# A change to a kernel

A Trainium2 kernel in raw Bass. Each change is traced through the code before it is run; then its result is given, and at the end why.

## The inputs

From the reference program:

~~~python
kernel_name = 'mk_recurrent_d1_jaxref_r4_57a778'
~~~

The reference program's inputs, by name, type and shape:

~~~text
L0_attn_x: float32 [16, 512, 256]
L0_attn_ln0_w: float32 [256]
L0_attn_ln0_b: float32 [256]
L0_attn_ln1_w: float32 [256]
L0_attn_ln1_b: float32 [256]
L0_attn_ln2_w: float32 [256]
L0_attn_ln2_b: float32 [256]
L0_attn_time_decay: float32 [256]
L0_attn_time_first: float32 [256]
L0_attn_tmk: float32 [256]
L0_attn_tmv: float32 [256]
L0_attn_tmr: float32 [256]
L0_attn_Wk: float32 [256, 256]
L0_attn_Wv: float32 [256, 256]
L0_attn_Wr: float32 [256, 256]
L0_attn_Wo: float32 [256, 256]
L0_attn_cmk: float32 [256]
L0_attn_cmr: float32 [256]
L0_attn_Wfk: float32 [1024, 256]
L0_attn_Wfr: float32 [256, 256]
L0_attn_Wfv: float32 [256, 1024]
L0_ffn_Wg: float32 [256, 8]
L0_ffn_W1: float32 [8, 256, 512]
L0_ffn_W2: float32 [8, 512, 256]
~~~

## The kernel

This version passes the check below. Parts that the changes do not touch are left out, as marked.

~~~python
from contextlib import ExitStack
import concourse.bass as bass
from concourse import mybir
F32 = mybir.dt.float32
I32 = mybir.dt.int32
F32R = mybir.dt.float32r
ALU = mybir.AluOpType
ACT = mybir.ActivationFunctionType
AX_X = mybir.AxisListType.X
ds = bass.ds
P = 128
ROUTER_ROUNDS = 3
BIT_ROUND = 4
SELECT_ROUND = BIT_ROUND + 7
# ... lines 15 to 21 stand in the diff
        self.eng, self.sem, self.per_run, self.run, self.waited = eng, sem, per_run, run, waited
        self.k = 0
    def then(self, ins):
        ins.then_inc(self.sem, 1)
        self.k += 1
        return self.k
    def wait(self, k=None):
        self.eng.wait_ge(self.sem, self.run * self.per_run + (self.k if k is None else k))
        if not isinstance(self.run, int):
            self.eng.sem_inc(self.waited)
    def end(self):
        assert self.k == self.per_run, (self.k, self.per_run)
def rwkv_times_moe(nc, x, xT, vec, ln0_w, ln0_b, WkT, WvT, WrT, WoT, WfkT, WfrT, WfvT, Wg, W1, W2,
                   consts, tile_iota, token_ids, pad_rows, sorted_list, xs_rows, out):
    T, C = x.shape
    SEQ = 512
    NB = T // SEQ
    CH = C // P
    J = SEQ // P
# ... lines 41 to 43 left out
    E, _, F = W1.shape
# ... lines 45 to 47 left out
    NT = sorted_list.shape[0] // P
    NCH = NTILE // J
    LT = NTILE // (NB - LIST_ROUND)
    assert CH == 2 and J == 4 and E * NCH == P and NT >= NTILE + E - 1 and NT % RING == 0
    assert NB == 4 * (ROUTER_ROUNDS + 1) and BIT_ROUND == ROUTER_ROUNDS + 1 and NTILE % LT == 0
    with ExitStack() as ctx:
# ... lines 54 to 57 left out
        s_ring = sb("s_ring", [P, 4 * J * C])
# ... lines 59 to 63 left out
        w0_bc = sb("w0_bc", [P, C])
        b0_bc = sb("b0_bc", [P, C])
# ... lines 66 to 77 left out
        mv1 = sb("mv1", [P, J, 2])
# ... lines 79 to 84 left out
        mix_hi, mix_lo = (sb(n, [P, CH, SEQ], F32R) for n in ("mix_hi", "mix_lo"))
# ... lines 86 to 89 left out
        def part(n):
            at[0] += n
            assert at[0] <= ARENA
            return arena[:, at[0] - n:at[0]]
        first_dead = at[0]
        mixA = part(3 * CH * SEQ).rearrange("p (m c t) -> p m c t", m=3, c=CH)
        kvs = part(3 * CH * SEQ).rearrange("p (m c t) -> p m c t", m=3, c=CH)
        E1 = part(CH * SEQ).rearrange("p (c t) -> p c t", c=CH)
        E2 = part(CH * SEQ).rearrange("p (c t) -> p c t", c=CH)
# ... lines 99 to 112 stand in the diff
        wk, wv, wr, wo, wfr = (part(CH * C).rearrange("p (k n) -> p k n", k=CH) for _ in range(5))
        wfk = kf2.rearrange("p h t -> p (h t)")[:, 0:CH * HID].rearrange("p (k n) -> p k n", k=CH)
        wfv = part(HC * C).rearrange("p (k n) -> p k n", k=HC)
        DESK = 10240
        desk = sb("desk", [P, DESK])
        xa = [desk[:, i * 1024:(i + 1) * 1024].rearrange("p (j c) -> p j c", j=J) for i in range(2)]
        xta = [desk[:, 2048 + i * 1024:3072 + i * 1024].rearrange("p (k t) -> p k t", k=CH) for i in range(2)]
        ra = 4096
# ... lines 121 to 126 left out
        logits, probs, work, pexp, selT, oneT, win, mask8 = (routing() for _ in range(8))
# ... lines 128 to 145 left out
        rows = ring(2 * C, RING)
        xn_t = ring(C, 2)
        xnT = [a.rearrange("p (k t) -> p k t", k=CH) for a in ring(C, 2)]
        w1_t = [a.rearrange("p (k f) -> p k f", k=CH) for a in ring(CH * F, 2)]
        hT_t = [a.rearrange("p (f t) -> p f t", f=FK) for a in ring(F, 2)]
        th_t = ring(C, 2)
        out_t = ring(C, RING)
        list_sb = sb("list_sb", [P, NT, 4], I32)
        row_idx = [sb(f"row_idx{i}", [P, 1], I32) for i in range(RING)]
        s_idx = sb("s_idx", [P, RING], I32)
        out_idx = [sb(f"out_idx{i}", [P, 1], I32) for i in range(RING)]
        info_t = [sb(f"info_t{i}", [P, 4]) for i in range(RING)]
        psT = ctx.enter_context(nc.psum_tensor("psT", [P, 2, 512], F32))
        psM = ctx.enter_context(nc.psum_tensor("psM", [P, 3, 512], F32))
        psKV = ctx.enter_context(nc.psum_tensor("psKV", [P, 2, 512], F32))
        psR = ctx.enter_context(nc.psum_tensor("psR", [P, 512], F32))
        names = """waited params_in ident_in consts_in xa_in0 xa_in1 xta_in0 xta_in1 weights_in proj_w_in wg_in halved
# ... lines 163 to 169 stand in the diff
        kf_done relu_done sq_done fr_done sigf_done kv_done s_done s_mult rstd1_step rstd2_step
        rows_zeroed idx_ready s_idx_ready info_ready xn_done turned mlp_in_ready h_done gelu_done y_done tanh_done
        combine_step combined""".split()
        names += [f"{n}{i}" for n in ("gathered", "s_gathered") for i in range(RING)] + [f"rows_out{i}" for i in range(RING)]
        S = {n: sem(n) for n in names}
        def tile_row(b):
            return s_ring[:, ds((b & 3) * (J * C), J * C)]
        def wait_run(eng, s, value):
# ... lines 178 to 183 stand in the diff
        y_ps = [psM[:, 2, 0:C], psR[:, 0:C]]
        def steps(eng, step, first=-3):
            for t in range(first, RING):
                step(t, t % RING, t // RING)
            with eng.Fori(1, NT // RING - 1) as g:
                for i in range(RING):
                    step(RING * g + i, i, g)
            for t in range(NT - RING, NT):
# ... lines 192 to 194 left out
        def _(sp):
            def load_tokens(n):
                if n >= 2:
                    sp.wait_ge(S["a_stats"], n - 1)
                sp.dma_start(xa[n % 2], xrows[:, n * J:(n + 1) * J, :]).then_inc(S[f"xa_in{n % 2}"], 16)
            def load_channels(n):
                if n >= 2:
                    sp.wait_ge(S["logits_done"], n - 1)
                sp.dma_start(xta[n % 2], xT_k[:, :, n * SEQ:(n + 1) * SEQ]).then_inc(S[f"xta_in{n % 2}"], 16)
            def load_weights(ready, *pairs):
                for w_sb, w_dram in pairs:
                    sp.dma_start(w_sb, w_dram.rearrange("(k p) n -> p k n", p=P)).then_inc(S[ready], 16)
            def load_x(b):
                sp.dma_start(x_in, xrows[:, ds(b * J, J), :]).then_inc(S["x_in"], 16)
            def copy_x(b):
                sp.dma_start(xs_store[:, ds(b * J, J), 0:C], xrows[:, ds(b * J, J), :]).then_inc(S["x_out"], 16)
            def x_free(b):
                wait_run(sp, S["embedded"], b)
            def store_s(b):
                wait_run(sp, S["s_done"], b + 1)
                sp.dma_start(xs_store[:, ds(b * J, J), C:2 * C],
                             tile_row(b).rearrange("p (j c) -> p j c", j=J)).then_inc(S["s_out"], 16)
            load_tokens(0)
            sp.dma_start(x_in, xrows[:, 0:J, :]).then_inc(S["x_in"], 16)
            load_tokens(1)
            sp.dma_start(cst[:], consts[:, 0:5 * P].rearrange("p (i q) -> p i q", i=5)).then_inc(S["ident_in"], 16)
            sp.dma_start(wg_sb.rearrange("p (k e) -> p k e", k=CH),
                         Wg.rearrange("(k p) e -> p k e", p=P)).then_inc(S["wg_in"], 16)
            sp.dma_start(vecs[:], vec.rearrange("(c p) n -> p c n", p=P)).then_inc(S["params_in"], 16)
            sp.dma_start(w0_bc[:], ln0_w.partition_broadcast(P)).then_inc(S["params_in"], 16)
            sp.dma_start(b0_bc[:], ln0_b.partition_broadcast(P)).then_inc(S["params_in"], 16)
# ... lines 226 to 231 left out
            load_weights("weights_in", (wo, WoT), (wfv, WfvT), (wfk, WfkT), (wfr, WfrT))
            sp.dma_start(erev, consts[:, 5 * P:5 * P + E]).then_inc(S["consts_in"], 16)
            sp.dma_start(iota_sb[0:1, :], tile_iota).then_inc(S["consts_in"], 16)
            sp.dma_start(ids_sb, token_ids).then_inc(S["consts_in"], 16)
            sp.dma_start(sorted_list, pad_rows).then_inc(S["pads_out"], 16)
            x_free(1)
            load_x(1)
            for n in (4, 5):
# ... lines 240 to 260 stand in the diff
                             W2[e].rearrange("(k p) f -> p k f", p=P)).then_inc(S["w2_in"], 16)
            store_s(NB - 3)
            for b in range(NB - 5, NB):
                copy_x(b)
            sp.wait_ge(S["list_scattered"], 16 * NTILE)
            sp.dma_start(list_sb[:].rearrange("p n w -> p (n w)"),
                         sorted_list.rearrange("(p n) w -> p (n w)", p=P)).then_inc(S["list_in"], 16)
            sp.wait_ge(S["att_done"], CH * NB)
            for e in range(E):
                sp.dma_start(w1_sb.rearrange("p (e k f) -> p e k f", e=E, k=CH)[:, e],
                             W1[e].rearrange("(k p) f -> p k f", p=P)).then_inc(S["w1_in"], 16)
            store_s(NB - 2)
            store_s(NB - 1)
        @block.gpsimd
        def _(pool):
            pool.memset(minus_half[:], -0.5).then_inc(S["pool_const"], 1)
            pool.wait_ge(S["pool_const"], 1)
            mv = mvA.rearrange("p (n s) -> p n s", s=2)
            sv = small.rearrange("p (k n) -> p k n", n=NTILE)
            def norm_scales(g, first, last):
                st = Steps(pool, S["pow_ready"], 8, g, S["waited"])
                n = slice(first * J, (last + 1) * J)
                mean, var, half = mv[:, n, 0], mv[:, n, 1], minus_half[:, n]
# ... lines 284 to 303 left out
            def add_to_list(b, half):
                wait_run(pool, S["list_cur"], b - (LIST_ROUND - 1))
                if isinstance(b, int) and b == LIST_ROUND:
# ... lines 307 to 309 left out
                                            info_cur[:, j, :], None).then_inc(S["list_scattered"], 16)
            def rstd(b, stats, mv, lnw, cf, step, ready):
                st = Steps(pool, S[step], 2, b, S["waited"])
                wait_run(pool, S[stats], b + 1)
                pool.tensor_scalar(lnw[:, 0], mv[:, :, 1], EPS, 1.0, ALU.add, ALU.mult)
                st.then(pool.tensor_scalar(lnw[:, 1], mv[:, :, 0], -1.0, 0.0, ALU.mult, ALU.add))
                st.wait()
                st.then(pool.tensor_tensor(cf[:, 0], lnw[:, 0], minus_half[:, 0:J], ALU.pow))
# ... lines 318 to 323 stand in the diff
                rstd(b, "ln2_stats", mv2, lnw2, cf2, "rstd2_step", "cf2_ready")
            def zero_rows():
                pool.wait_ge(S["att_done"], CH * NB)
# ... lines 327 to 342 stand in the diff
            for b in range(ROUTER_ROUNDS):
                round_(b)
                norm_scales(b + 2, 4 * b + 4, 4 * b + 7)
# ... lines 346 to 354 stand in the diff
                                        bass.IndirectOffsetOnAxis(row_idx[i][:, 0:1], axis=0),
                                        bounds_check=T - 1, oob_is_err=False).then_inc(S[f"gathered{i}"], 16)
            def gather_s(t):
                pool.wait_ge(S["s_idx_ready"], 1)
                pool.indirect_dma_start(rows[t][:, C:2 * C], None, xs_rows.rearrange("t (h c) -> (t h) c", h=2),
                                        bass.IndirectOffsetOnAxis(s_idx[:, t:t + 1], axis=0),
                                        bounds_check=2 * T - 1, oob_is_err=False).then_inc(S[f"s_gathered{t}"], 16)
            def scatter(t, i):
# ... lines 363 to 367 left out
            for t in range(RING):
                gather(t, t, slice(0, C), x[:, :])
            pool.wait_ge(S["x_out"], 16 * NB)
            pool.wait_ge(S["s_out"], 16 * NB)
            for t in range(RING):
                gather_s(t)
            with pool.Fori(0, NT // RING - 1) as g:
# ... lines 375 to 382 left out
        def _(act):
            act.wait_ge(S["params_in"], 48)
            act.activation(wneg[:], vecs[:, :, V["decay"]], ACT.Exp).then_inc(S["decay_exp"], 1)
            def norm0(b):
                wait_run(act, S["fetched"], b + 1)
                wait_run(act, S["x_in"], 16 * b + 16)
                for j in range(J):
                    ins = act.activation(x_in[:, j], x_in[:, j], ACT.Identity,
                                         scale=stats_cur[:, j, 0:1], bias=stats_cur[:, j, 1:2])
                ins.then_inc(S["x0_ready"], 1)
            def norm(b, cf, cf_ready, ready):
                wait_run(act, S[cf_ready], b + 1)
                xs = tile_row(b)
                for j in range(J):
                    ins = act.activation(hn[:, j], xs[:, j * C:(j + 1) * C], ACT.Identity,
                                         scale=cf[:, 0, j:j + 1], bias=cf[:, 1, j:j + 1])
                ins.then_inc(S[ready], 1)
            def affine(b, tr_done, w, bias, ready):
                wait_run(act, S[tr_done], b + 1)
                for c in range(CH):
                    act.activation(hT[:, c, 1:SEQ + 1], psT[:, c, :], ACT.Identity,
                                   scale=vecs[:, c, V[w]:V[w] + 1], bias=vecs[:, c, V[bias]:V[bias] + 1]
                                   ).then_inc(S[ready], 1)
            def norm1(b):
                if not (isinstance(b, int) and b < 2):
                    wait_run(act, S["tr2_done"], b - 1)
                norm(b, cf1, "cf1_ready", "hn1_ready")
            def affine1(b):
                if not (isinstance(b, int) and b < 2):
                    wait_run(act, S["mixr2_done"], b - 1)
                affine(b, "tr1_done", "ln1_w", "ln1_b", "h1_ready")
            def norm2(b):
                if not (isinstance(b, int) and b == NB - 1):
                    wait_run(act, S["tr1_done"], b + 2)
                norm(b, cf2, "cf2_ready", "hn2_ready")
            def affine2(b):
                if not (isinstance(b, int) and b == NB - 1):
                    wait_run(act, S["mix1_done"], 2 * b + 4)
                    wait_run(act, S["mixr1_done"], b + 2)
# ... lines 422 to 432 left out
            def exponents(b, c):
                wait_run(act, S["pre_done"], b * CH + (c + 1))
                act.activation(E2[:, c], qb[c], ACT.Relu, bias=wneg[:, c:c + 1]).then_inc(S["relu2_done"], 1)
            def exps(b):
                act.activation(E1, E1, ACT.Exp).then_inc(S["exp_done"], 1)
                wait_run(act, S["relu2_done"], b * CH + CH)
                act.activation(E2, E2, ACT.Exp, scale=-1.0).then_inc(S["exp_done"], 1)
            def logs(b):
                for c in range(CH):
                    wait_run(act, S["state_done"], b * CH + (c + 1))
                    act.activation(lb[c][:, 1:SEQ + 1], lb[c][:, 1:SEQ + 1], ACT.Ln).then_inc(S["log_done"], 1)
            def shares(b):
                for c in range(CH):
                    wait_run(act, S["gap_done"], b * CH + (c + 1))
                    act.activation(E1[:, c], qb[c], ACT.Tanh, scale=-0.5, bias=half_w[:, c:c + 1]
                                   ).then_inc(S["past_done"], 1)
                for c in range(CH):
                    act.activation(E2[:, c], qb[c], ACT.Tanh, scale=-0.5, bias=half_u[:, c:c + 1]
# ... lines 451 to 466 left out
                    act.wait_ge(S["fr_done"], 2 * b + (u + 1))
                    act.activation(sigf[:, u * 512:(u + 1) * 512], psM[:, (HC + u) % 3, :],
                                   ACT.Tanh, scale=0.5).then_inc(S["sigf_done"], 1)
            def relus(b, *chunks):
                for h in chunks:
                    relu(b, h)
            def squares(b, *chunks):
# ... lines 474 to 482 stand in the diff
                        relus(b - 1, h)
                        squares(b - 1, h - 1)
                shares(b)
                if ffn:
                    relus(b - 1, 6, 7)
                    squares(b - 1, 5, 6, 7)
                if softmax:
                    act.wait_ge(S["route_exp_in"], 1)
                    act.activation(probs, logits, ACT.Exp).then_inc(S["route_exp_out"], 1)
                if ahead:
                    norm1(b + 1)
                if ffn:
# ... lines 495 to 502 stand in the diff
                    take_kvr(b + 1, 2, 4)
                affine2(b)
                for c in range(CH):
                    if ahead:
                        take_kvr(b + 1, 4 + c, 5 + c)
                        exponents(b + 1, c)
# ... lines 509 to 514 stand in the diff
            act.wait_ge(S["weights_in"], 16 * 4)
            act.activation(wfk_hi[:], wfk, ACT.Copy).then_inc(S["wfk_hi_done"], 1)
            take_kvr(0, 0, 2)
            norm0(1)
            take_kvr(0, 2, 4)
            exponents(0, 0)
            exponents(0, 1)
            exps(0)
            take_kvr(0, 4, 6)
            round_(0, ffn=False)
            with act.Fori(1, ROUTER_ROUNDS) as b:
                round_(b)
            round_(ROUTER_ROUNDS, softmax=True)
            with act.Fori(BIT_ROUND, NB - 2) as b:
                round_(b)
            round_(NB - 2, further=False)
            round_(NB - 1, ahead=False)
            relus(NB - 1, 0, 1)
            for h in range(2, HC):
                squares(NB - 1, h - 2)
                relus(NB - 1, h)
            sigmoid_fr(NB - 1)
            squares(NB - 1, HC - 2, HC - 1)
            def xn(t, i, g):
                act.wait_ge(S[f"gathered{i}"], g * 16 + 16)
                wait_run(act, S["info_ready"], t + 1)
                if not (isinstance(t, int) and t < 2):
                    wait_run(act, S["turned"], t - 1)
                nf = info_t[i]
                act.activation(xn_t[i % 2], rows[i][:, 0:C], ACT.Identity, scale=nf[:, 2:3], bias=nf[:, 3:4]
# ... lines 545 to 564 left out
            steps(act, step)
        @block.tensor
        def _(pe):
# ... lines 568 to 609 left out
            def turn(b, ready, done):
                wait_run(pe, S[ready], b + 1)
# ... lines 612 to 615 left out
            def turn1(b):
                if not (isinstance(b, int) and b < 2):
                    wait_run(pe, S["h2_ready"], CH * b - CH)
                turn(b, "hn1_ready", "tr1_done")
# ... lines 620 to 622 left out
            def project(b, *ms):
                for m in ms:
# ... lines 625 to 627 left out
                    else:
                        wait_run(pe, S["mixr1_done"], b + 1)
# ... lines 630 to 644 left out
            def project_out(b):
# ... lines 646 to 649 left out
                for j in range(J):
                    for c in range(CH):
                        ins = pe.matmul(psM[:, 1 + j // 2, (j % 2) * C:(j % 2 + 1) * C],
                                        att[:, c, j * P:(j + 1) * P], wo[:, c, :], start=(c == 0), stop=(c == CH - 1))
# ... lines 654 to 678 left out
            def receptance(b):
                wait_run(pe, S["mixr2_done"], b + 1)
                for u in range(2):
                    pe.wait_ge(S["relu_done"], b * HC + (HC + u - 2))
                    for j in (2 * u, 2 * u + 1):
                        for k in range(CH):
                            ins = pe.matmul(psM[:, (HC + u) % 3, (j % 2) * C:(j % 2 + 1) * C],
# ... lines 686 to 688 left out
            def channel_out(b, j):
# ... lines 690 to 693 left out
                for h in range(HC):
                    ins = pe.matmul(psKV[:, j // 2, (j % 2) * C:(j % 2 + 1) * C], kf2[:, h, j * P:(j + 1) * P],
                                    wfv[:, h, :], start=(h == 0), stop=(h == HC - 1))
                ins.then_inc(S["kv_done"], 1)
            def round_(b, extra, ffn=True, ahead=True):
                if ffn:
                    hidden(b - 1, extra, b)
                    receptance(b - 1)
                    channel_out(b - 1, 0)
                else:
                    extra(b, 0)
                if ahead:
                    turn1(b + 1)
                if ffn and ahead:
                    channel_out(b - 1, 1)
                project_out(b)
                if not ahead:
                    channel_out(b - 1, 1)
                extra(b, 1)
                if ahead:
                    project(b + 1, 0, 1)
                extra(b, 2)
                if ffn:
                    channel_out(b - 1, 2)
                turn2(b)
                if ahead:
                    project(b + 1, 2)
                if ffn:
                    channel_out(b - 1, 3)
                extra(b, 3)
# ... lines 724 to 733 left out
            round_(0, router_point, ffn=False)
            with pe.Fori(1, ROUTER_ROUNDS) as b:
                round_(b, router_point)
            round_(ROUTER_ROUNDS, softmax)
            with pe.Fori(BIT_ROUND, SELECT_ROUND) as b:
                round_(b, sum_bit)
            round_(SELECT_ROUND, route)
            with pe.Fori(LIST_ROUND, NB - 1) as b:
                round_(b, nothing)
            round_(NB - 1, nothing, ahead=False)
# ... lines 744 to 763 left out
            def mlp_out(t, i):
                src = expert_at[0:1, t:t + 1] if isinstance(t, int) else expert_at[0:1, ds(t, 1)]
                w = pe.value_load(src, min_val=0, max_val=(E - 1) * FK * C)
# ... lines 767 to 769 left out
                for f in range(FK):
                    ins = pe.matmul(y_ps[i % 2], hT_t[i % 2][:, f, :], w2_sb[:, ds(w + f * C, C)],
# ... lines 772 to 782 left out
            channel_out(NB - 1, 3)
            pe.wait_ge(S["w2_in"], 16 * E)
            pe.wait_ge(S["relu_done"], HC * NB)
            pe.wait_ge(S["sigf_done"], 2 * NB)
            mlp_in(0, 0)
            steps(pe, step, 0)
        @block.vector
        def _(v):
# ... lines 791 to 798 stand in the diff
                v.wait_ge(S["decay_exp"], 1)
                v.tensor_scalar(half_w[:], wneg[:], 0.5, None, ALU.mult)
                v.tensor_scalar(wneg[:], wneg[:], -1.0, None, ALU.mult)
# ... lines 802 to 808 stand in the diff
                v.tensor_tensor(wfk_lo[:], wfk, wfk_hi[:].bitcast(F32), ALU.subtract).then_inc(S["halved"], 1)
                v.wait_ge(S["halved"], 1)
            def router_weights():
                v.wait_ge(S["wg_mean"], 1)
                for k in range(CH):
                    ins = v.scalar_tensor_tensor(wgc[:, k * E:(k + 1) * E], psR[:, 0:E], -1.0 / C,
                                                 wg_sb[:, k * E:(k + 1) * E], ALU.mult, ALU.add)
                ins.then_inc(S["wg_ready"], 1)
# ... lines 817 to 840 left out
            over_e = lambda a: a.rearrange("p (t o) -> p t o", o=1).to_broadcast([P, NTILE, E])
            sm = lambda k: small[:, k * NTILE:(k + 1) * NTILE]
            def scores():
# ... lines 844 to 851 left out
                v.wait_ge(S["pow_ready"], 8 * (ROUTER_ROUNDS + 2))
                R.then(v.tensor_tensor(te(logits), te(logits), info[:, :, 2:3].to_broadcast([P, NTILE, E]), ALU.mult))
# ... lines 854 to 856 left out
                v.tensor_tensor(te(logits), te(logits), over_e(sm(6)), ALU.subtract).then_inc(S["route_exp_in"], 1)
# ... lines 858 to 872 left out
            t_f, bit, cand, kept, cnt = (tiny[:, k:k + 1] for k in range(5))
            def try_bit(b, point):
# ... lines 875 to 880 left out
                else:
                    wait_run(v, S["bit_summed"], (b - BIT_ROUND) * 4 + bits)
                    v.tensor_scalar(bit.bitcast(I32), bit.bitcast(I32), 1, None, ALU.logical_shift_right)
                    st.then(v.scalar_tensor_tensor(kept, psR[:, 0:1], float(CAP), cand, ALU.is_ge, ALU.mult))
                    st.wait()
                    st.then(v.tensor_tensor(t_f, t_f, kept, ALU.max))
# ... lines 887 to 901 left out
            def count_ties():
                v.wait_ge(S["bit_summed"], 30)
                v.wait_ge(S["bit_counted"], 30)
                R.then(v.scalar_tensor_tensor(kept, psR[:, 0:1], float(CAP), cand, ALU.is_ge, ALU.mult))
                R.wait()
                R.then(v.tensor_tensor(t_f, t_f, kept, ALU.max))
# ... lines 908 to 912 left out
                R.then(v.tensor_tensor_scan(win, ones[:, 0:1].to_broadcast([P, SEQ]), work, 0.0, ALU.mult, ALU.add))
            def select():
# ... lines 915 to 917 left out
                R.then(v.tensor_tensor(tiny[:, 8:9], tiny[:, 7:8], psR[:, 1:2], ALU.subtract))
# ... lines 919 to 923 left out
            def choose():
# ... lines 925 to 943 left out
                R.then(v.tensor_tensor(te(work), te(work),
                                       erev.rearrange("p (o e) -> p o e", o=1).to_broadcast([P, NTILE, E]), ALU.mult))
# ... lines 946 to 954 left out
            def place_tokens():
# ... lines 956 to 969 left out
                R.then(v.tensor_tensor(c8(4), c8(3), c8(2), ALU.subtract))
                R.wait()
                R.then(v.tensor_scalar(c8(5), c8(4), float(P), -1.0, ALU.mult, ALU.add))
                R.then(v.tensor_tensor(work, work, logits, ALU.subtract))
                R.wait()
                R.then(v.tensor_tensor(et(work), et(work), c8(5).rearrange("p (e o) -> p e o", o=1).to_broadcast([P, E, NTILE]),
# ... lines 976 to 994 left out
                R.then(v.tensor_tensor(tw3, iota_sb[0:1, :].rearrange("p (n o) -> p n o", o=1).to_broadcast([1, NT, E]),
                                       c8(3)[0:1, :].rearrange("p (o e) -> p o e", o=1).to_broadcast([1, NT, E]), ALU.is_ge))
# ... lines 997 to 1003 left out
            def list_part(b):
                n = b - LIST_ROUND
                if not (isinstance(b, int) and b == LIST_ROUND):
# ... lines 1007 to 1010 left out
                              ).then_inc(S["list_cur"], 1)
            def listing(b, point):
                if point == 0:
                    list_part(b)
            def fetch(b):
                if not (isinstance(b, int) and b == 0):
                    wait_run(v, S["x0_ready"], b)
# ... lines 1018 to 1027 stand in the diff
                    ins = v.bn_aggr(mv[:, j], bnst[:, j])
                ins.then_inc(S[ready], 1)
# ... lines 1030 to 1036 stand in the diff
                for c in range(CH):
                    v.wait_ge(S[ready], CH * b + (c + 1))
                    st.then(v.tensor_tensor(dmix[:, c], hT[:, c, 1:SEQ + 1], hT[:, c, 0:SEQ], ALU.subtract))
                for i, (dst, m, done) in enumerate(outs):
                    for c in range(CH):
                        if i == 0:
                            st.wait(c + 1)
                        ins = v.scalar_tensor_tensor(dst[:, c], dmix[:, c], vecs[:, c, V[m]:V[m] + 1],
                                                     hT[:, c, 0:SEQ], ALU.mult, ALU.add)
# ... lines 1046 to 1050 left out
            def mix1(b):
                if not (isinstance(b, int) and b < 2):
                    wait_run(v, S["mix2_done"], b - 1)
                mix(b, "h1_ready", "mix1_step", [(mixA[:, 0], "tmk", "mix1_done"), (mixA[:, 1], "tmv", "mix1_done"),
                                                 (mixA[:, 2], "tmr", "mixr1_done")])
            def mix2(b):
                mix(b, "h2_ready", "mix2_step", [(kx, "cmk", "mixk_done"), (mixB_r, "cmr", "mixr2_done")])
                for c in range(CH):
                    v.wait_ge(S["mixk_hi"], CH * b + (c + 1))
                    ins = v.tensor_tensor(mix_lo[:, c], kx[:, c], mix_hi[:, c].bitcast(F32), ALU.subtract)
                ins.then_inc(S["mix2_done"], 1)
            def wkv_start(b):
                st = Steps(v, S["wkv_step"], WKV_STEPS, b, S["waited"])
                for c in range(CH):
                    v.wait_ge(S["kvr_ready"], b * (3 * CH) + (c + 1))
                    st.then(v.tensor_tensor_scan(pp[c][:, 1:SEQ + 1], wneg[:, c:c + 1].to_broadcast([P, SEQ]),
                                                 kvs[:, 0, c, :], -1e38, ALU.add, ALU.max))
                for c in range(CH):
                    st.wait(1 + c)
                    st.then(v.tensor_tensor(qb[c], pp[c][:, 0:SEQ], kvs[:, 0, c, :], ALU.subtract))
                for c in range(CH):
                    st.wait(3 + c)
                    v.tensor_scalar(E1[:, c], qb[c], wneg[:, c:c + 1], 0.0, ALU.add, ALU.min).then_inc(S["pre_done"], 1)
            def wkv_state(b):
                v.wait_ge(S["exp_done"], 2 * b + 2)
                for c in range(CH):
                    v.tensor_tensor_scan(lb[c][:, 1:SEQ + 1], E1[:, c], E2[:, c], 0.0, ALU.mult, ALU.add
                                         ).then_inc(S["state_done"], 1)
            def wkv_gap(b):
                for c in range(CH):
                    wait_run(v, S["log_done"], b * CH + (c + 1))
                    v.tensor_tensor(qb[c], qb[c], lb[c][:, 0:SEQ], ALU.add).then_inc(S["gap_done"], 1)
            def wkv_mix(b):
                st = Steps(v, S["wkv_step"], WKV_STEPS, b, S["waited"])
# ... lines 1085 to 1117 stand in the diff
                for c in range(CH):
                    st.wait(sums[c])
                    v.scalar_tensor_tensor(att[:, c], r[:, c], 1.0, E2[:, c], ALU.add, ALU.mult
                                           ).then_inc(S["att_done"], 1)
# ... lines 1122 to 1136 stand in the diff
                else:
                    extra(b, 1)
                wkv_mix(b)
                if not (isinstance(b, int) and b < 2):
                    extra(b, 1)
            def residual1(b):
                st = Steps(v, S["ln2_step"], 1, b, S["waited"])
                v.wait_ge(S["o_done"], b + 1)
                xs = tile_row(b)
                v.tensor_tensor(xs, xs, psM[:, 1:3, :].rearrange("p b n -> p (b n)"), ALU.add).then_inc(S["x2_done"], 1)
                wait_run(v, S["x2_done"], b + 1)
                moments(b, mv2, st, "ln2_stats")
                st.end()
            def gate_out(b):
                v.wait_ge(S["kv_done"], J * b + J)
                v.wait_ge(S["sigf_done"], 2 * b + 2)
                v.scalar_tensor_tensor(sigf, sigf, 1.0, psKV[:].rearrange("p b n -> p (b n)"), ALU.add, ALU.mult
                                       ).then_inc(S["s_mult"], 1)
            def residual2(b):
# ... lines 1156 to 1162 stand in the diff
                    v.wait_ge(S["params_in"], 48)
                v.tensor_tensor(x_in, x_in, over_j(w0_bc), ALU.mult).then_inc(S["scaled0"], 1)
            def embed_shift(b):
                wait_run(v, S["scaled0"], b + 1)
                v.tensor_tensor(tile_row(b).rearrange("p (j c) -> p j c", j=J), x_in, over_j(b0_bc), ALU.add
                                ).then_inc(S["embedded"], 1)
            def index_of(t):
                return list_sb[:, t, 0:1] if isinstance(t, int) else list_sb[:, ds(t, 1), 0:1].rearrange("p n w -> p (n w)")
# ... lines 1171 to 1183 left out
            def round_(b, extra, ffn=True, ahead=True, further=True):
                wkv(b, extra, ahead, further)
                if ahead:
                    mix1(b + 1)
                residual1(b)
                extra(b, 2)
                if ahead:
                    wkv_start(b + 1)
                else:
                    first_indices()
                extra(b, 3)
                mix2(b)
            statistics(0, 0, 0)
            router_weights()
            v.wait_ge(S["pow_ready"], 8)
            fetch(0)
            statistics(1, 1, 0)
            embed_scale(0)
            embed_shift(0)
            moments1(0)
            statistics(2, 0, 1)
            statistics(3, 1, 1)
            decay_parts()
            mix1(0)
            v.wait_ge(S["pow_ready"], 16)
            fetch(1)
            wkv_start(0)
            prepare()
            round_(0, router_point, ffn=False)
            for b in range(1, ROUTER_ROUNDS):
                if b == 2:
                    v.wait_ge(S["pow_ready"], 24)
                round_(b, router_point)
            round_(ROUTER_ROUNDS, softmax)
            with v.Fori(BIT_ROUND, SELECT_ROUND) as b:
                round_(b, try_bit)
            round_(SELECT_ROUND, route)
            round_(LIST_ROUND, route)
            with v.Fori(LIST_ROUND + 1, NB - 2) as b:
                round_(b, listing)
            round_(NB - 2, listing, further=False)
            round_(NB - 1, listing, ahead=False, further=False)
            gate_out(NB - 2)
            residual2(NB - 2)
            def mlp_input(t, i):
# ... lines 1229 to 1234 left out
                v.tensor_copy(xnT[i % 2].rearrange("p k t -> p (k t)"), psT[:, i % 2, 0:C]
                              ).then_inc(S["mlp_in_ready"], 1)
            def combine(t, i, g):
# ... lines 1238 to 1243 left out
                st.then(v.scalar_tensor_tensor(out_t[i], y_ps[i % 2], info_t[i][:, 1:2],
                                               rows[i][:, C:2 * C], ALU.mult, ALU.mult))
# ... lines 1246 to 1248 left out
                v.tensor_tensor(out_t[i], th, rows[i][:, 0:C], ALU.add).then_inc(S["combined"], 1)
# ... lines 1250 to 1267 left out
            steps(v, step, 0)
def kernel(**inputs):
# ... lines 1270 to 1274 left out
    T, C = x.shape
    E = a["L0_ffn_Wg"].shape[1]
    names = dict(ln1_w="ln1_w", ln1_b="ln1_b", ln2_w="ln2_w", ln2_b="ln2_b", decay="time_decay",
                 first="time_first", tmk="tmk", tmv="tmv", tmr="tmr", cmk="cmk", cmr="cmr")
# ... lines 1279 to 1283 left out
    NT = T // P + E
# ... lines 1285 to 1301 left out
    args = [nc.dram_tensor(n, v.shape, mybir.dt.from_np(v.dtype), kind="ExternalInput").ap() for n, v in feeds.items()]
    args.append(nc.dram_tensor("sorted_list", (NT * P, 4), I32, kind="Internal").ap())
    args.append(nc.dram_tensor("xs_rows", (T, 2 * C), F32, kind="Internal").ap())
    args.append(nc.dram_tensor("out_0_dram", (T, C), F32, kind="ExternalOutput").ap())
# ... lines 1306 to 1308 left out
~~~

## The check

Each version is built for the chip and then run in the instruction-level simulator with its race detector on. The run must end, and the outputs must be finite and agree with the reference within bounds. A version can fail by a data race, a semaphore race, a deadlock, NaN or inf, wrong values, a read of memory that it has not written, or a refusal by the build. The simulator fills memory that was never written with NaN and refuses most reads of bytes that still belong to an earlier tile. The race detector takes semaphore waits and drains, with what follows from them, as order. Queue order serves between TensorE's matmuls and transposes, except in the row-tile case below; on another engine it does not order a compute instruction's write after an earlier compute instruction's read, whatever the distance. It also counts as data races, when nothing orders them, two engines on one PSUM bank and 32-partition quadrant, reads included; two matmuls from different row tiles of one tiling mode into one bank and quadrant; and two Pool instructions in which different Q7 cores both read or both write the same 16 partitions, the cores being counted from each operand's start partition. A wait on an engine's compute instruction covers its earlier compute instructions. Most reads of SBUF or PSUM bytes last written under another tensor's name are refused, padding included.

## Change 1, to the kernel above

~~~diff
--- before.py
+++ after.py
@@ -15,7 +15,7 @@
 LIST_ROUND = SELECT_ROUND + 1
 RING = 6
 R_PEXP, R_COUNTS, R_SEL, R_ONEHOT, R_KEPT, R_ALL = 9, 13, 18, 30, 31, 54
-WKV_STEPS = 16
+WKV_STEPS = 14
 PARAMS = ["ln1_w", "ln1_b", "ln2_w", "ln2_b", "decay", "first", "tmk", "tmv", "tmr", "cmk", "cmr"]
 class Steps:
     def __init__(self, eng, sem, per_run, run, waited):
@@ -99,14 +99,13 @@
         qb = [part(SEQ) for _ in range(CH)]
         pp = [part(SEQ + 1) for _ in range(CH)]
         lb = [part(SEQ + 1) for _ in range(CH)]
-        yy = [part(SEQ + 1) for _ in range(CH)]
+        x_in = part(J * C).rearrange("p (j c) -> p j c", j=J)
         att = part(CH * SEQ).rearrange("p (c t) -> p c t", c=CH)
         dmix = part(CH * SEQ).rearrange("p (c t) -> p c t", c=CH)
         kx = part(CH * SEQ).rearrange("p (c t) -> p c t", c=CH)
         hT = part(CH * (SEQ + 1)).rearrange("p (c t) -> p c t", c=CH)
         hn = part(J * C).rearrange("p (j c) -> p j c", j=J)
         moe_end = at[0]
-        x_in = part(J * C).rearrange("p (j c) -> p j c", j=J)
         mixB_r = part(CH * SEQ).rearrange("p (c t) -> p c t", c=CH)
         kf2 = part(HC * SEQ).rearrange("p (h t) -> p h t", h=HC)
         sigf = part(J * C)
@@ -163,7 +162,7 @@
         a_step a_stats logits_done logits_kept wg_mean wg_ready decay_exp pool_const columns_set
         var_ready pow_ready bit_step bit_counted bit_summed route_step route_pe route_exp_in route_exp_out
         probs_turned routed pads_out list_cur list_scattered list_in w1_in w2_in
-        x_in x_out s_out fetched x0_ready scaled0 embedded moments_step ln1_stats cf1_ready hn1_ready tr1_done
+        x_in x_out s_out fetched x0_ready scaled0 embedded moments_step moments_begun ln1_stats cf1_ready hn1_ready tr1_done
         h1_ready mix1_step mix1_done mixr1_done proj_done kvr_ready wkv_step pre_done relu2_done exp_done att_done o_done
         state_done log_done gap_done past_done now_done
         x2_done ln2_step ln2_stats cf2_ready hn2_ready tr2_done h2_ready mix2_step mixk_done mixk_hi wfk_hi_done mix2_done mixr2_done
@@ -178,6 +177,7 @@
             eng.wait_ge(s, value)
             if not isinstance(value, int):
                 eng.sem_inc(S["waited"])
+        over_j = lambda a: a[:].rearrange("p (o c) -> p o c", o=1).to_broadcast([P, J, C])
         xT_k = xT.rearrange("(k p) t -> p k t", p=P)
         xrows = x.rearrange("(n p) c -> p n c", p=P)
         xs_store = xs_rows.rearrange("(n p) c -> p n c", p=P)
@@ -240,21 +240,18 @@
                 load_tokens(n)
                 load_channels(n)
             for b in range(ROUTER_ROUNDS):
-                if b + 2 == 4:
-                    store_s(0)
-                    sp.wait_ge(S["s_out"], 16)
                 x_free(b + 2)
                 load_x(b + 2)
                 for n in range(4 * b + 6, min(4 * b + 10, NB)):
                     load_tokens(n)
                     load_channels(n)
-            store_s(1)
+            store_s(0)
             with sp.Fori(5, NB) as b:
                 x_free(b)
-                wait_run(sp, S["s_out"], (b - 3) * 16)
                 load_x(b)
-                store_s(b - 3)
+                store_s(b - 4)
                 copy_x(b - 5)
+            store_s(NB - 4)
             sp.wait_ge(S["routed"], 1)
             for e in range(E):
                 sp.dma_start(w2_sb.rearrange("p (e k f) -> p e k f", e=E, k=FK)[:, e],
@@ -318,6 +315,18 @@
                 st.wait()
                 pool.tensor_tensor(cf[:, 1], lnw[:, 1], cf[:, 0], ALU.mult).then_inc(S[ready], 1)
                 st.end()
+            def embed_scale(b):
+                wait_run(pool, S["x0_ready"], b + 1)
+                if not (isinstance(b, int) and b == 2):
+                    wait_run(pool, S["moments_begun"], b)
+                pool.tensor_tensor(x_in, x_in, over_j(w0_bc), ALU.mult).then_inc(S["scaled0"], 1)
+            def embed_shift(b):
+                wait_run(pool, S["scaled0"], b + 1)
+                wait_run(pool, S["mixr1_done"], b)
+                if not (isinstance(b, int) and b < 4):
+                    wait_run(pool, S["s_out"], (b - 3) * 16)
+                pool.tensor_tensor(tile_row(b).rearrange("p (j c) -> p j c", j=J), x_in, over_j(b0_bc), ALU.add
+                                   ).then_inc(S["embedded"], 1)
             def rstd1(b):
                 rstd(b, "ln1_stats", mv1, lnw1, cf1, "rstd1_step", "cf1_ready")
             def rstd2(b):
@@ -327,16 +336,24 @@
                 for i in range(RING):
                     ins = pool.memset(rows[i], 0.0)
                 ins.then_inc(S["rows_zeroed"], 1)
-            def round_(b, listing=False, ahead=True):
+            def round_(b, listing=False, ahead=True, further=True):
+                first = isinstance(b, int) and b == 0
                 if listing:
                     add_to_list(b, 0)
+                if further and not first:
+                    embed_scale(b + 2)
                 if ahead:
                     rstd1(b + 1)
                 if listing:
                     add_to_list(b, 1)
                 if not ahead:
                     zero_rows()
+                if further and not first:
+                    embed_shift(b + 2)
                 rstd2(b)
+                if first:
+                    embed_scale(b + 2)
+                    embed_shift(b + 2)
             norm_scales(0, 0, 0)
             rstd1(0)
             norm_scales(1, 1, 3)
@@ -346,9 +363,10 @@
             with pool.Fori(ROUTER_ROUNDS, LIST_ROUND) as b:
                 round_(b)
             round_(LIST_ROUND, listing=True)
-            with pool.Fori(LIST_ROUND + 1, NB - 1) as b:
+            with pool.Fori(LIST_ROUND + 1, NB - 2) as b:
                 round_(b, listing=True)
-            round_(NB - 1, listing=True, ahead=False)
+            round_(NB - 2, listing=True, further=False)
+            round_(NB - 1, listing=True, ahead=False, further=False)
             def gather(t, i, columns=slice(0, 2 * C), source=xs_rows[:, :]):
                 wait_run(pool, S["idx_ready"], t + 1)
                 pool.indirect_dma_start(rows[i][:, columns], None, source,
@@ -474,9 +492,12 @@
                 for h in chunks:
                     square(b, h)
             def round_(b, ffn=True, ahead=True, softmax=False, further=True):
+                first = isinstance(b, int) and b == 0
                 if ffn:
                     relus(b - 1, 0, 1)
                     squares(b - 1, 0)
+                if further and not first:
+                    norm0(b + 2)
                 logs(b)
                 if ffn:
                     for h in range(2, 6):
@@ -495,8 +516,6 @@
                     sigmoid_fr(b - 1)
                 if ahead:
                     affine1(b + 1)
-                    if further:
-                        norm0(b + 2)
                     take_kvr(b + 1, 0, 2)
                 norm2(b)
                 if ahead:
@@ -509,6 +528,8 @@
                     split_mix(b, c)
                 if ahead:
                     exps(b + 1)
+                if first:
+                    norm0(2)
             norm0(0)
             norm1(0)
             affine1(0)
@@ -791,8 +812,7 @@
             v.memset(hT[:, :, 0:1], 0.0)
             for c in range(CH):
                 v.memset(pp[c][:, 0:1], -1e38)
-                v.memset(lb[c][:, 0:1], 0.0)
-                ins = v.memset(yy[c][:, 0:1], 0.0)
+                ins = v.memset(lb[c][:, 0:1], 0.0)
             ins.then_inc(S["columns_set"], 1)
             v.wait_ge(S["columns_set"], 1)
             def decay_parts():
@@ -802,7 +822,7 @@
                 v.tensor_scalar(half_u[:], vecs[:, :, V["first"]], 0.5, None, ALU.mult)
             def prepare():
                 v.wait_ge(S["weights_in"], 16 * 4)
-                v.tensor_scalar(wo.rearrange("p k n -> p (k n)"), wo.rearrange("p k n -> p (k n)"), 0.125, None, ALU.mult)
+                v.tensor_scalar(wo.rearrange("p k n -> p (k n)"), wo.rearrange("p k n -> p (k n)"), 0.25, None, ALU.mult)
                 v.tensor_scalar(wfv.rearrange("p k n -> p (k n)"), wfv.rearrange("p k n -> p (k n)"), 0.5, None,
                                 ALU.mult)
                 v.wait_ge(S["wfk_hi_done"], 1)
@@ -1018,10 +1038,12 @@
                 v.tensor_copy(stats_cur[:].rearrange("p j s -> p (j s)"),
                               stats0[:].rearrange("p t s -> p (t s)")[:, ds(b * (2 * J), 2 * J)]
                               ).then_inc(S["fetched"], 1)
-            def moments(b, mv, st, ready):
+            def moments(b, mv, st, ready, begun=None):
                 xs = tile_row(b)
                 for j in range(J):
                     ins = v.bn_stats(bnst[:, j], xs[:, j * C:(j + 1) * C])
+                    if j == 0 and begun:
+                        ins.then_inc(S[begun], 1)
                 st.then(ins)
                 st.wait()
                 for j in range(J):
@@ -1030,7 +1052,7 @@
             def moments1(b):
                 st = Steps(v, S["moments_step"], 1, b, S["waited"])
                 wait_run(v, S["embedded"], b + 1)
-                moments(b, mv1, st, "ln1_stats")
+                moments(b, mv1, st, "ln1_stats", "moments_begun")
                 st.end()
             def mix(b, ready, step, outs):
                 st = Steps(v, S[step], CH, b, S["waited"])
@@ -1085,33 +1107,29 @@
                 st.k = 2 * CH
                 val, r = kvs[:, 1], kvs[:, 2]
                 v.wait_ge(S["kvr_ready"], b * (3 * CH) + 3 * CH)
-                kept, fresh = [], []
+                kept, steps = [], []
                 for c in range(CH):
                     wait_run(v, S["past_done"], b * CH + (c + 1))
                     kept.append(st.then(v.tensor_scalar(pp[c][:, 1:SEQ + 1], E1[:, c], -0.5, 0.5, ALU.mult, ALU.add)))
                 for c in range(CH):
                     st.wait(kept[c])
-                    fresh.append(st.then(v.scalar_tensor_tensor(E1[:, c], E1[:, c], 1.0, val[:, c], ALU.add, ALU.mult)))
-                means = []
-                for c in range(CH):
-                    st.wait(fresh[c])
-                    means.append(st.then(v.tensor_tensor_scan(yy[c][:, 1:SEQ + 1], pp[c][:, 1:SEQ + 1], E1[:, c],
-                                                              0.0, ALU.mult, ALU.add)))
-                news = []
-                for c in range(CH):
-                    st.wait(means[c])
-                    news.append(st.then(v.scalar_tensor_tensor(val[:, c], val[:, c], 2.0, yy[c][:, 0:SEQ],
-                                                               ALU.mult, ALU.subtract)))
+                    steps.append(st.then(v.tensor_tensor(E1[:, c, 1:SEQ], val[:, c, 1:SEQ], val[:, c, 0:SEQ - 1],
+                                                         ALU.subtract)))
+                dist = []
+                for c in range(CH):
+                    st.wait(steps[c])
+                    dist.append(st.then(v.tensor_tensor_scan(lb[c][:, 1:SEQ + 1], pp[c][:, 0:SEQ], E1[:, c],
+                                                             0.0, ALU.mult, ALU.add)))
                 wait_run(v, S["now_done"], b * CH + CH)
-                steps_to = []
-                for c in range(CH):
-                    st.wait(news[c])
-                    steps_to.append(st.then(v.scalar_tensor_tensor(E2[:, c], E2[:, c], 1.0, val[:, c],
-                                                                   ALU.add, ALU.mult)))
+                back = []
+                for c in range(CH):
+                    st.wait(dist[c])
+                    back.append(st.then(v.scalar_tensor_tensor(E2[:, c], E2[:, c], -1.0, lb[c][:, 1:SEQ + 1],
+                                                               ALU.add, ALU.mult)))
                 sums = []
                 for c in range(CH):
-                    st.wait(steps_to[c])
-                    sums.append(st.then(v.scalar_tensor_tensor(E2[:, c], yy[c][:, 0:SEQ], 2.0, E2[:, c],
+                    st.wait(back[c])
+                    sums.append(st.then(v.scalar_tensor_tensor(E2[:, c], val[:, c], 2.0, E2[:, c],
                                                                ALU.mult, ALU.add)))
                 if not (isinstance(b, int) and b == 0):
                     wait_run(v, S["o_done"], b)
@@ -1122,15 +1140,19 @@
                 st.end()
             def wkv(b, extra, ahead, further):
                 wkv_state(b)
-                if ahead:
-                    embed_scale(b + 1)
+                first = isinstance(b, int) and b == 0
+                if first:
+                    embed_scale(1)
                 extra(b, 0)
                 wkv_gap(b)
+                if first:
+                    embed_shift(1)
                 if ahead:
-                    embed_shift(b + 1)
                     moments1(b + 1)
-                    if further:
-                        fetch(b + 2)
+                    if first:
+                        fetch(2)
+                    if further and not (isinstance(b, int) and b == NB - 3):
+                        fetch(b + 3)
                 if not (isinstance(b, int) and b < 2):
                     gate_out(b - 2)
                     residual2(b - 2)
@@ -1156,7 +1178,6 @@
                 wait_run(v, S["s_mult"], b + 1)
                 xs = tile_row(b)
                 v.tensor_tensor(xs, xs, sigf, ALU.add).then_inc(S["s_done"], 1)
-            over_j = lambda a: a[:].rearrange("p (o c) -> p o c", o=1).to_broadcast([P, J, C])
             def embed_scale(b):
                 wait_run(v, S["x0_ready"], b + 1)
                 if isinstance(b, int) and b == 0:
~~~

### Trace

1. Hunks in order.
- `WKV_STEPS` goes from 16 to 14.
- `yy` is removed and `x_in` moves before `moe_end`.
- Semaphore `moments_begun` is added.
- `over_j` is hoisted.
- SP: `store_s` shifts by one block and its `s_out` waits go.
- Pool gains `embed_scale`/`embed_shift` for blocks 2 and up, touching `x_in` and `s_ring`. Its round order and last loop change.
- ACT: `norm0(b + 2)` moves to the start of a round, except in round 0, where it comes last.
- DVE: the `yy` memset goes and `wo` is scaled by 0.25. `moments` gains `begun`. The attention arithmetic is rewritten over `lb`, `pp`, `E1`, `E2`. `wkv` keeps embed only for block 1 and fetches `b + 3`.

2. Space. The region before `moe_end` held three pairs of 513-word rows besides `hT`. One pair (1026 words) becomes `x_in` (1024), so the region shrinks by 2 words and the arena total also falls by 2. The MoE carving in lines 128 to 145 is left out. The printed rings can be summed, but the rest of the carving is in those lines, so the sum cannot be fully formed. With E=8 and F=512, the rings take 9216 words and `w1_sb` 8192, which is 17408 against 17414, so it would fit.

3. Step count. `st.k = 2 * CH` is 4. `kept` brings it to 6, `steps` to 8, `dist` to 10, `back` to 12 and `sums` to 14. `WKV_STEPS` = 14 agrees with `st.end()`.

4. Is the new recurrence right? Let D[t] = v[t] - m[t-1]. Then D[t] = (1-s[t-1])·D[t-1] + v[t]-v[t-1]. The scan reads `pp[c][:, 0:SEQ]`, whose element t is `kept[t-1]`, so the shift matches. `E1[:, c, 0]` is not rewritten and holds tanh of about +5e37 (from -1e38 times -0.5), which is 1. Hence D[0] = -1e38·0 + 1 = 1, which is finite. `kept[0]` = 0.5 - 0.5 = 0, so D[1] = v1 - v0, as wanted. At t=0, `E2` - 1 is also 0, so the output is v[0]. `sums` is twice the output and `r + 1` is twice the sigmoid, so 0.25 in `wo` is the right factor.

5. Hazards there. `lb` is overwritten after `wkv_gap` read it: `gap_done`, then ACT, then `past_done`, which DVE waits on for both c. `E1` is written after `st.wait(kept[c])`. `val` is now read until `sums`. ACT refills it from projections that PE issues after `project_out(b)`, which reads `att`. Its wait is in left-out lines, but the `att` read needs `att_done`. No fault appears here.

6. SP order. `embed_shift(4)` on Pool needs `s_out` ≥ 16, from `store_s(0)`. That is issued after `load_x(4)` and before the loop's `x_free(5)`. In the loop, trip 8 issues `load_x(8)` and then `store_s(4)`; `embed_shift(8)` needs (8-3)·16 = 80, that is stores 0 to 4. The last trip, 15, issues `store_s(11)`, then `store_s(12)`, `store_s(13)` and the rest follow. All blocks are stored once.

7. `moments_begun`. `moments1(b)` increments it on the j=0 `bn_stats`, while `st.then(ins)` sits on j=3, so no instruction carries both. Pool's `embed_scale(3)` waits for 3, meaning `moments1(2)`, which DVE runs in round 1, the same round. `embedded` and `scaled0` get DVE increments 1 and 2, then Pool's. Pool's third needs `x0_ready` ≥ 3, which follows `load_x(2)` and `embedded` ≥ 2, so the increments are ordered.

8. Do fetches and `norm0` interleave without a cycle? Take a middle round, b=5. DVE `fetch(8)` waits `x0_ready` ≥ 8, met by `norm0(7)`, which ACT runs at the start of round 5 before `logs(5)`. `norm0(7)` needs `fetched` ≥ 8 from `fetch(7)` in DVE round 4, and `load_x(7)` after `embedded` ≥ 7, from Pool round 4. That trip is free of a cycle.

9. Round 0 is different. In DVE `wkv(0, ...)`, `first` is true, and after `moments1(1)` come two fetches:
- `fetch(2)` waits `x0_ready` ≥ 2. ACT supplies this through `norm0(0)` and `norm0(1)` before its round 0, so it passes.
- `if further and not (isinstance(b, int) and b == NB - 3): fetch(b + 3)` has `further` at its default True and NB - 3 = 13, so `fetch(3)` runs and waits `x0_ready` ≥ 3.
The third increment can only come from `norm0(2)`.

10. Where does ACT run `norm0(2)`? `if further and not first: norm0(b + 2)` skips round 0. The only call is `if first: norm0(2)`, after `exps(b + 1)` at the very end of round 0. Before it in ACT's stream stands `norm2(0)`, which waits `cf2_ready` ≥ 1. Pool's `rstd2(0)` raises that after waiting `ln2_stats` ≥ 1, and `ln2_stats` comes from `residual1(0)` on DVE.

11. DVE `round_(0)` calls `wkv(0)` in full and only then `mix1(1)` and `residual1(0)`. `fetch(3)` lies inside `wkv(0)`, ahead of `wkv_mix(0)`. ACT actually stops even earlier: its `affine1(1)` can finish, but `take_kvr(1, 0, 2)` needs projections that PE issues after `project_out(0)`, which needs `wkv_mix(0)`. The cycle is therefore: DVE `fetch(3)` → ACT `norm0(2)` → ACT `norm2(0)` → Pool `rstd2(0)` → DVE `residual1(0)`, which is behind `fetch(3)`.

12. Could anything else lift `x0_ready` to 3? The printed increments of `x0_ready` are only in `norm0`, one per call on its last activation. Each engine issues its stream in program order, so ACT cannot reach `norm0(2)` first. Pool's round 0 embeds also come after `rstd2(0)` and wait `x0_ready` ≥ 3 themselves. The cycle stands on every schedule.

13. Anything met sooner? Before that point DVE's embed of block 1 and `fetch(2)` follow existing waits: `embed_shift(1)` waits `scaled0` ≥ 2, and `fetch(2)` comes after `norm0(1)` read `stats_cur`. Pool's new operands are fp32 SBUF tensors with a broadcast, which gives no ground for a refusal, and its first embed is never reached. No race or bad value shows up in the part that runs.

14. Weighing. The arithmetic, the step counts and the later rounds hold. The certain fault is the wait of `fetch(3)` in round 0 on an increment that lies behind DVE's own later work. The forecast is a deadlock in the first round.

Verdict before the run: it deadlocks (chance of passing: 3 in 100).

### Result

The version deadlocked.

~~~text
DeadlockException: Deadlock detected!
simulate(): machine quiescent with 52 timeline(s) still parked — deadlock:
  core 0 I-2134: parked on SemWait { wait: SyncWait { sync_type: semaphore, id: 161, ant_name: Some("att_done"), wait_mode: sem_ge_imm, wait_value: Some(2), wait_reg: None }, receive_overhead_ns: 29 }
  core 0 I-279: parked on SemWait { wait: SyncWait { sync_type: semaphore, id: 170, ant_name: Some("ln2_stats"), wait_mode: sem_ge_imm, wait_value: Some(1), wait_reg: None }, receive_overhead_ns: 35 }
[cut]
~~~

## Trying a fix

Steps 9 to 11 found it: `att_done` ≥ 2 and `ln2_stats` ≥ 1, in the cut message, await DVE work behind `fetch(3)`. The lookahead slips at least once more: `fetch(4)` precedes the `pow_ready` 24 wait, and, if the one-trip `v.Fori` yields no integer, its trip 13 escapes the `NB - 3` test and fetches block 16.

~~~diff
--- before.py
+++ after.py
@@ -1152,5 +1152,5 @@
                     if first:
                         fetch(2)
-                    if further and not (isinstance(b, int) and b == NB - 3):
+                    elif further and not (isinstance(b, int) and b == NB - 3):
                         fetch(b + 3)
                 if not (isinstance(b, int) and b < 2):
@@ -1232,6 +1232,7 @@
             prepare()
             round_(0, router_point, ffn=False)
+            fetch(3)
             for b in range(1, ROUTER_ROUNDS):
-                if b == 2:
+                if b == 1:
                     v.wait_ge(S["pow_ready"], 24)
                 round_(b, router_point)
@@ -1241,6 +1242,5 @@
             round_(SELECT_ROUND, route)
             round_(LIST_ROUND, route)
-            with v.Fori(LIST_ROUND + 1, NB - 2) as b:
-                round_(b, listing)
+            round_(NB - 3, listing)
             round_(NB - 2, listing, further=False)
             round_(NB - 1, listing, ahead=False, further=False)
~~~

After DVE's round 0, `fetch(3)` can wait for `norm0(2)` with nothing of that round behind it, and it still precedes `norm0(3)`, which ACT needs before `logs(1)`. The 24 wait follows the round 0 statistics, which likely suffice for Pool's `norm_scales(2, 4, 7)`. Writing round 13 with an integer makes sure of the skip, leaving sixteen fetches. The main risk is a race in the moved `x_in` or left-out MoE carving, hidden until now by the deadlock. Chance of passing: 77 in 100.

The patched version deadlocked.

~~~text
DeadlockException: Deadlock detected!
simulate(): machine quiescent with 52 timeline(s) still parked — deadlock:
  core 0 I-1703: parked on SemWait { wait: SyncWait { sync_type: semaphore, id: 141, ant_name: Some("fetched"), wait_mode: sem_ge_imm, wait_value: Some(18), wait_reg: None }, receive_overhead_ns: 4 }
  core 0 I-203: parked on SemWait { wait: SyncWait { sync_type: semaphore, id: 187, ant_name: Some("s_done"), wait_mode: sem_ge_imm, wait_value: Some(14), wait_reg: None }, receive_overhead_ns: 0 }
  core 0 I-3396: parked on DeviceAcquire { device: Engine { engine: PE, component: WAIT_STAGE }, role: OTHER, parts: DeviceParts { mask: 65535, mode: 0 } }
  core 0 I-3396: parked on SemWait { wait: SyncWait { sync_type: semaphore, id: 182, ant_name: Some("relu_done"), wait_mode: sem_ge_imm, wait_value: Some(115), wait_reg: None }, receive_overhead_ns: 29 }
[cut]
~~~

### A second try, on top of the first

The first fault is gone, and another that it hid now shows. `fetched` ≥ 18 is the wait of `norm0(17)`, yet only blocks 0 to 15 exist and DVE fetches sixteen times. Change 1 lifted ACT's `norm0(b + 2)` out of `if ahead:` and left `if further and not first`. The last call, `round_(NB - 1, ahead=False)`, keeps `further` at True, so with b = 15 it runs `norm0(17)`. ACT has then raised `relu_done` to 14·8 + 2 = 114; PE's wait for 115 needs the next relu, behind it. The `s_done` ≥ 14 wait is `store_s(13)`, whose `residual2(13)` DVE reaches in its last round. The message is cut after these. The repair must keep ACT's last round from asking for a block; Pool's and DVE's last calls already pass `further=False`.

~~~diff
--- before.py
+++ after.py
@@ -550,5 +550,5 @@
                 round_(b)
             round_(NB - 2, further=False)
-            round_(NB - 1, ahead=False)
+            round_(NB - 1, ahead=False, further=False)
             relus(NB - 1, 0, 1)
             for h in range(2, HC):
~~~

With `further=False`, ACT's calls are `norm0(0)` to `norm0(15)`, matching sixteen fetches and sixteen loads of `x_in`. ACT then goes from the first relus of block 14 to `logs(15)`, as in the kernel before the change. The run already reached the last round without a reported race. What remains unseen is that round's end and the MoE part, whose rings likely reuse the space of `x_in`; its last use lies before `att_done` reaches its full count. Chance of passing: 86 in 100.

The patched version passed the check.

The runs confirm both deadlocks and their cures; the patched version was not run on a chip. No run tested the `pow_ready` or `v.Fori` hunk alone. "escapes the `NB - 3` test" is unproven: it supposes that a one-trip `Fori` yields no integer. The `if b == 1:` wait holds all of DVE's round 1, more order than `fetch(4)` needs; it could stand directly before that call. The moved embeds all stay.

## Why change 1 failed

The rule that decides the first deadlock is that each engine issues its own stream in order, so a wait may not stand, on its engine, ahead of work that its awaited increment needs. Before the change `wkv(0, ...)` fetched only block 2, whose increment `norm0(1)` gives ahead of ACT's round 0.

The second has another rule: a wait for a count needs that many increments, and only sixteen blocks are fetched. Before the change ACT's call stood inside `if ahead:`, which the last round skips whatever `further` is.

A chip would hang too: the Trainium skill's page "Debugging Trainium Hangs" names an unsatisfiable set of semaphore waits as a cause.

The trace in hindsight. The forecast was right. Steps 9 to 11 decided it.

Step 2 is false in "the arena total also falls by 2": `yy` (1026 words) goes and `x_in` only moves, so the total falls by 1026; only the part before `moe_end` falls by 2.

Step 14 is false in "later rounds hold". ACT's last round asks for a block that does not exist, a second deadlock, which the first try's run showed. `fetch(4)`, now in round 1, also precedes the wait for `pow_ready` ≥ 24: likely a race, not run, since the `norm_scales` writes are left out. The patched version has neither.

The space sum assumed left-out lines. The attention arithmetic, untested in the failing version, passed the check in the patched one.

To carry over. When a prefetch and its producer move to different rounds, check in every round, the peeled first and last ones above all, that neither the awaited increment nor anything ahead of it on its own engine needs the waiter's later work. Check too that each flag such as `further` still excludes calls past the last block once an enclosing `if ahead` is gone.
